# Token-shift feed-forward, Mamba selective-scan mixer, and a second feed-forward layer

A Trainium2 kernel in raw Bass, and a series of changes to it. Each change is traced through the code, then its result is given.

The kernel runs a feed-forward phase, a selective-scan mixer and another feed-forward phase, each as one block with a hand-written queue per engine and semaphores between the queues. The mixer handles chunks of T = 256 tokens, and each chunk is NU = 32 units: ND = 8 channel blocks of NG = 4 units, each unit holding SG = 4 states. In a unit ScalarE writes `da`, GpSimd writes `dbu`, VectorE scans into an `hp` slot and multiplies by C, GpSimd adds pairs of states, and TensorE sums the states into `ps_y`. The `AT` table and its lags place the projections of this chunk and the next into those units, and the projections rotate through the four `ps_m` banks under the waits of `bank_free`. `over_chunks` runs the 32 chunk bodies on each compute engine, with a prologue and an epilogue where the engine has one.

## The inputs

The reference program's inputs, by name, type and shape:

~~~text
L0_attn_inp: float32 [4, 2048, 512]
L0_attn_W_in: float32 [512, 2048]
L0_attn_conv_w: float32 [4, 1, 1024]
L0_attn_conv_b: float32 [1024]
L0_attn_W_x: float32 [1024, 32]
L0_attn_W_dt: float32 [1024, 1024]
L0_attn_b_dt: float32 [1024]
L0_attn_W_out: float32 [1024, 512]
L0_attn_A: float32 [1024, 16]
L0_attn_D: float32 [1024]
L0_ffn_W_r: float32 [512, 512]
L0_ffn_W_k: float32 [512, 512]
L0_ffn_W_v: float32 [512, 512]
L0_ffn_mu_r: float32 [512]
L0_ffn_mu_k: float32 [512]
~~~

## The kernel

This version passes the check below. Parts that the changes do not touch are left out, as marked.

~~~python
from contextlib import ExitStack
import concourse.bass as bass
from concourse import mybir
F32 = mybir.dt.float32
F32R = mybir.dt.float32r
ALU = mybir.AluOpType
ACT = mybir.ActivationFunctionType
P = 128
BATCH, SEQ, DM = 4, 2048, 512
DI, DS, KC = 1024, 16, 4
EPS = 1e-5
NB = DM // P
ND = DI // P
PAD_L, PAD_R = 1, 2
FT = 512
FJ = FT // P
FC = SEQ // FT
NX = FC
T = 256
TJ = T // P
TH = T + PAD_L + PAD_R
MC = SEQ // T
SG = 4
NG = DS // SG
NU = NG * ND
NH = 8
NM = 2
NL = 4
NA = 2
NP = 4
ROW = SEQ + PAD_L + PAD_R
TAIL = T + TH
def ffn_phase(nc, name, x_in, w_r, w_k, w_v, mu_r, mu_k, out, hT_pad=None):
    mixer = hT_pad is not None
    x_v = x_in.rearrange("b (c j p) d -> (b c) p j d", c=FC, p=P)
    out_v = out.rearrange("b (c j p) d -> (b c) p j d", c=FC, p=P)
    with ExitStack() as ctx:
        def sb(n, shape, dt=F32):
            return ctx.enter_context(nc.sbuf_tensor(f"{name}_{n}", shape, dt))
        def sem(n):
            return ctx.enter_context(nc.semaphore(f"{name}_{n}"))
        ident = sb("ident", [P, P])
        w_hi = sb("w_hi", [P, 3, NB, DM], F32R)
        w_lo = sb("w_lo", [P, 3, NB, DM], F32R)
        mu = sb("mu", [P, 2, NB])
        half = sb("half", [P, FJ])
        x = sb("x", [P, NX, FJ, DM])
        stats = sb("stats", [P, FJ, 6])
        mv = sb("mv", [P, 2, FJ, 2])
        ve = sb("ve", [P, 2, FJ])
        rstd = sb("rstd", [P, 2, FJ])
        mark = sb("mark", [P, 1])
        hx = sb("hx", [P, FJ, DM])
        xhT = sb("xhT", [P, 2, NB, FT + 1])
        dsh = sb("dsh", [P, NB, FT])
        mix = sb("mix", [P, NB, FT])
        xr_hi = sb("xr_hi", [P, NB, FT], F32R)
        xr_lo = sb("xr_lo", [P, NB, FT], F32R)
        xk_hi = sb("xk_hi", [P, NB, FT], F32R)
        xk_lo = sb("xk_lo", [P, NB, FT], F32R)
        ka = sb("ka", [P, NB, FT])
        ka_hi = sb("ka_hi", [P, NB, FT], F32R)
        ka_lo = sb("ka_lo", [P, NB, FT], F32R)
        rt = sb("rt", [P, FJ, DM])
        h2 = sb("h2", [P, FJ, DM]) if mixer else None
        h2T = sb("h2T", [P, NB, TAIL]) if mixer else None
        zpad = h2T
        w_nat = (rt, ka, dsh)
        ps_kr = [ctx.enter_context(nc.psum_tensor(f"{name}_ps_kr{n}", [P, 512], F32)) for n in range(2)]
        ps_v = [ctx.enter_context(nc.psum_tensor(f"{name}_ps_v{n}", [P, 512], F32)) for n in range(2)]
        ps_t = [ctx.enter_context(nc.psum_tensor(f"{name}_ps_t{n}", [P, 512], F32)) for n in range(2)]
# ... lines 72 to 106 left out
        def over_chunks(eng, prologue, body):
            if prologue:
                prologue()
            with eng.Fori(0, BATCH - 1) as b:
                for c in range(FC):
                    body(b, c, FC * b + c, 0)
            for c in range(FC):
                body(BATCH - 1, c, FC * (BATCH - 1) + c, FC - c)
        def norms_before_2(i, left):
            return 2 * i + 3 - {1: 2, 2: 1}.get(left, 0)
        @block.sync
        def _(sp):
            for n, w in enumerate((w_r, w_k, w_v)):
                sp.dma_start(w_nat[n][:, :, :], w.rearrange("(o p) c -> p o c", p=P)).then_inc(s_w, 16)
            for n, m in enumerate((mu_r, mu_k)):
                sp.dma_start(mu[:, n, :], m.rearrange("(o p) -> p o", p=P),
                             allow_slow_non_contiguous=True).then_inc(s_w, 16)
            for c in range(NX):
                sp.dma_start(x[:, c], x_v[c]).then_inc(s_x[c], 16)
            if mixer:
# ... lines 127 to 131 left out
                sp.dma_start(hT_pad[:, :, BATCH * ROW:], zpad[:, :, :]).then_inc(s_ht, 16)
            pads = (2 * BATCH + 1) * 16 if mixer else 0
            def body(b, c, i, left):
                sp.wait_ge(s_xs if mixer else s_x1, i + 1)
                sp.dma_start(out_v[i], x[:, c]).then_inc(s_out, 16)
                if left == 0:
                    sp.wait_ge(s_out, 16 * (i + 1))
                    sp.dma_start(x[:, c], x_v[i + NX]).then_inc(s_x[c], 16)
                if mixer:
                    sp.wait_ge(s_t2c, NB * (i + 1))
                    sp.dma_start(hT_pad[:, :, bass.ds(ROW * b + PAD_L + c * FT, FT)], h2T[:, :, 0:FT]).then_inc(s_ht, 16)
# ... lines 143 to 147 left out
        def _(pool):
# ... lines 149 to 155 left out
            def power(which, k):
                pool.wait_ge(s_ve, k + 1)
                nc.gpsimd.tensor_tensor(rstd[:, which], ve[:, which], half[:, :], ALU.pow).then_inc(s_rs, 1)
            def shift(i, slot):
                pool.wait_ge(s_tc, NB * (i + 1))
                pool.wait_ge(s_prev, i + 1)
                if not (isinstance(i, int) and i == 0):
                    pool.wait_ge(s_xr, i)
                nc.gpsimd.tensor_tensor(dsh[:, :, :], xhT[:, slot, :, 1:FT + 1], xhT[:, slot, :, 0:FT],
                                        ALU.subtract).then_inc(s_dsh, 1)
            def prologue():
                power(0, 0)
                shift(0, 0)
                power(0, 1)
                shift(1, 1)
                power(0, 2)
            def body(b, c, i, left):
                if left == 0 or left > 2:
                    shift(i + 2, c % 2)
                if mixer:
                    power(1, norms_before_2(i, left))
                    pool.wait_ge(s_h2, FJ * (i + 1))
                    nc.gpsimd.tensor_tensor(x[:, c], x[:, c], h2[:, :, :], ALU.add).then_inc(s_xs, 1)
                if left == 0 or left > 3:
                    power(0, norms_before_2(i, left) + 1 if mixer else i + 3)
# ... lines 181 to 183 left out
            def copy_weights():
                for g in range(3 * NB):
                    act.wait_ge(s_wt, g + 1)
                    nc.scalar.activation(w_hi[:, g // NB, g % NB, :], ps_t[g % 2][:, :], ACT.Copy).then_inc(s_wh, 1)
# ... lines 188 to 198 left out
            def high_xk(i):
                if not (isinstance(i, int) and i == 0):
                    act.wait_ge(s_kr, 2 * NB * i - NB)
                act.wait_ge(s_mk, NB * (i + 1))
                nc.scalar.activation(xk_hi[:, :, :], mix[:, :, :], ACT.Copy).then_inc(s_hi, 1)
            def high_xr(i):
                if not (isinstance(i, int) and i == 0):
                    act.wait_ge(s_kr, 2 * NB * i)
                act.wait_ge(s_mr, NB * (i + 1))
                nc.scalar.activation(xr_hi[:, :, :], mix[:, :, :], ACT.Copy).then_inc(s_hi, 1)
            def copy_k(i):
                for d in range(NB):
                    act.wait_ge(s_kr, 2 * NB * i + d + 1)
                    nc.scalar.activation(ka[:, d, :], ps_kr[d % 2][:, :], ACT.Relu).then_inc(s_kre, 1)
                    act.wait_ge(s_kre, 2 * NB * i + d + 1)
                    nc.scalar.activation(ka[:, d, :], ka[:, d, :], ACT.Square).then_inc(s_sq, 1)
                    act.wait_ge(s_sq, NB * i + d + 1)
                    nc.scalar.activation(ka_hi[:, d, :], ka[:, d, :], ACT.Copy).then_inc(s_relu, 1)
            def copy_r(i):
                if not (isinstance(i, int) and i == 0):
                    act.wait_ge(s_x1, i)
                for j in range(FJ):
                    act.wait_ge(s_kr, 2 * NB * i + NB + j + 1)
                    nc.scalar.activation(rt[:, j, :], ps_kr[j % 2][:, :], ACT.Tanh, scale=0.5).then_inc(s_kre, 1)
# ... lines 223 to 251 left out
        def _(dve):
            V = nc.vector
# ... lines 254 to 268 left out
            def norm1(i, slot, k, nth):
                dve.wait_ge(s_x[slot], 16 * nth)
                def free():
                    if not (isinstance(i, int) and i == 0):
                        dve.wait_ge(s_t, NB * i)
                norm(0, x[:, slot], hx, k, s_hx, free)
# ... lines 275 to 285 left out
            def mixed_k(i, slot):
                mixed(i, slot, 1, xk_lo, xk_hi, s_mk, s_xk)
            def mixed_r(i, slot):
                mixed(i, slot, 0, xr_lo, xr_hi, s_mr, s_xr)
            def split_k(i):
                for d in range(NB):
                    dve.wait_ge(s_relu, NB * i + d + 1)
                    V.tensor_tensor(ka_lo[:, d, :], ka[:, d, :], ka_hi[:, d, :].bitcast(F32),
                                    ALU.subtract).then_inc(s_ka, 1)
# ... lines 295 to 320 left out
                    def free():
                        if left in (1, 2):
                            dve.wait_ge(s_t2, NB * i)
                            dve.wait_ge(s_xs, i)
# ... lines 325 to 336 left out
        def _(pe):
            M = nc.tensor
            def turn_weights():
                for g in range(3 * NB):
                    if g >= 2:
                        pe.wait_ge(s_wc, g - 1)
                    for o in range(NB):
                        ins = M.transpose(ps_t[g % 2][:, o * P:(o + 1) * P],
                                          w_nat[g // NB][:, o, (g % NB) * P:(g % NB + 1) * P], ident[:, :])
                    ins.then_inc(s_wt, 1)
            def turn(i, src, ready, done, copied_before):
                pe.wait_ge(ready, FJ * (i + 1))
                for f in range(NB):
                    copied_before(f)
                    for j in range(FJ):
                        ins = M.transpose(ps_t[f % 2][:, j * P:(j + 1) * P], src[:, j, f * P:(f + 1) * P], ident[:, :])
                    ins.then_inc(done, 1)
# ... lines 354 to 375 left out
            def bank_free(n, first):
                if not (first and n < 2):
                    pe.wait_ge(s_kre, n - 1)
            def split_product(ps, terms):
                last = len(terms) - 1
                for n, (a_hi, a_lo, b_hi, b_lo) in enumerate(terms):
                    M.matmul(ps, a_hi, b_lo, start=(n == 0), stop=False)
                    M.matmul(ps, a_hi, b_hi, start=False, stop=False)
                    ins = M.matmul(ps, a_lo, b_hi, start=False, stop=(n == last))
                return ins
            def k_products(i):
                pe.wait_ge(s_xk, i + 1)
                for d in range(NB):
                    bank_free(2 * NB * i + d, isinstance(i, int) and i == 0 and d < 2)
                    o = slice(d * P, (d + 1) * P)
                    ins = split_product(ps_kr[d % 2][:, :], [
                        (w_hi[:, 1, f, o], w_lo[:, 1, f, o], xk_hi[:, f, :], xk_lo[:, f, :]) for f in range(NB)])
                    ins.then_inc(s_kr, 1)
            def r_products(i):
                pe.wait_ge(s_xr, i + 1)
                for j in range(FJ):
                    bank_free(2 * NB * i + NB + j, False)
                    t = slice(j * P, (j + 1) * P)
                    ins = split_product(ps_kr[j % 2][:, :], [
                        (xr_hi[:, f, t], xr_lo[:, f, t], w_hi[:, 0, f, :], w_lo[:, 0, f, :]) for f in range(NB)])
                    ins.then_inc(s_kr, 1)
            def v_products(i, c):
                pe.wait_ge(s_ka, NB * (i + 1))
                for j in range(FJ):
                    if j >= 2 or not (c == 0):
                        pe.wait_ge(s_vt, FJ * i + (j - 1 if j >= 2 else 0))
                    t = slice(j * P, (j + 1) * P)
                    ins = split_product(ps_v[j % 2][:, :], [
                        (ka_hi[:, d, t], ka_lo[:, d, t], w_hi[:, 2, d, :], w_lo[:, 2, d, :]) for d in range(NB)])
                    ins.then_inc(s_v, 1)
            def prologue():
                pe.wait_ge(s_id, 3)
                pe.wait_ge(s_w, 5 * 16)
                turn_weights()
                turn1(0)
                k_products(0)
                turn1(1)
                r_products(0)
# ... lines 419 to 429 left out
def bcast(ap, n):
    return ap.unsqueeze(1).to_broadcast([ap.shape[0], n, ap.shape[1]])
def mixer_phase(nc, hT_pad, xs_in, w_in, conv_w, conv_b, w_x, w_dt, b_dt, w_out, a_mat, d_vec, bc_dram, out):
    xs_v = xs_in.rearrange("b (c j p) d -> (b c) p j d", c=MC, p=P)
    out_v = out.rearrange("b (c j p) d -> (b c) p j d", c=MC, p=P)
    LAST = BATCH * MC - 1
    with ExitStack() as ctx:
        def sb(n, shape):
            return ctx.enter_context(nc.sbuf_tensor(f"mx_{n}", shape, F32))
        def sem(n):
            return ctx.enter_context(nc.semaphore(f"mx_{n}"))
# ... lines 441 to 454 left out
        en = sb("en", [P, 2, T])
        dl = sb("dl", [P, NL, T])
        du = sb("du", [P, 2, T])
        zs = sb("zs", [P, 2, T])
        gy = sb("gy", [P, 2, T])
        bs = sb("bs", [P, NG, SG, T])
        cs = sb("cs", [P, NG, SG, T])
        bc = sb("bc", [2 * DS, T])
        da = sb("da", [P, NA, SG, T])
        dbu = sb("dbu", [P, NM, SG, T])
        hp = sb("hp", [P, NH, SG, T])
        xo = sb("xo", [P, TJ, DM])
        ps_y = [ctx.enter_context(nc.psum_tensor(f"mx_ps_y{n}", [P, 512], F32)) for n in range(2)]
        ps_o = [ctx.enter_context(nc.psum_tensor(f"mx_ps_o{n}", [P, DM], F32)) for n in range(TJ)]
        ps_m = [ctx.enter_context(nc.psum_tensor(f"mx_ps_m{n}", [P, 512], F32)) for n in range(NP)]
# ... lines 470 to 477 left out
        s_pb = sem("bc_in_psum")
        s_pd = sem("dt_in_psum")
        s_po = sem("out_blocks_summed")
        s_c0 = sem("conv_tap0")
        s_cv = sem("conv_steps")
        s_cq = sem("conv_ready")
        s_ct = sem("conv_tanh")
        s_u = sem("u_ready")
        s_bc = sem("bc_copied")
        s_bcd = sem("bc_stored")
        s_bl = [sem(f"b_loaded{n}") for n in range(NG)]
        s_cl = [sem(f"c_loaded{n}") for n in range(NG)]
        s_abs = sem("dt_abs")
        s_rl = sem("dt_relu")
        s_en = sem("dt_exp")
        s_sp = sem("dt_log")
        s_dl = sem("delta_ready")
        s_du = sem("du_ready")
        s_m1 = sem("dbu_ready")
        s_da = sem("da_ready")
        s_sc = sem("scanned")
        s_m2 = sem("hc_ready")
        s_pr = sem("pairs_added")
        s_r = sem("states_summed")
        s_st = sem("state_kept")
        s_zt = sem("z_tanh")
        s_zs = sem("zs_ready")
        s_yd = sem("yd_ready")
        s_g = sem("gated")
        s_x = sem("xs_loaded")
        s_o = sem("out_ready")
        s_out = sem("out_stored")
        s_rst = sem("state_zeroed")
        block = ctx.enter_context(nc.Block())
        mean_w = hp[:, 0, 0, 0:P]
        AT = {
            "in": [n - NU for n in (0, 2, 5, 7, 10, 12, 15, 17)],
            "bc": [24 - NU],
            "dt": [NG * b - 2 * NG - 2 for b in range(ND)],
            "gate": [NG * b + 1 for b in range(ND)],
        }
        AT["dt0"] = [n - 1 for n in AT["dt"]]
        DT_EARLY = 4
        YG_AT = [NG * b + NG + 4 for b in range(ND)]
        OUT_AT = [n + 2 for n in YG_AT]
        EVAC_AT = [OUT_AT[-1] + 1]
        TAP, TANH, SILU = 2, 3, 3
        GATE, COPY = 2, 2
        RELU, EXP, ADD = 2, 2, 1
        LOG_AT = [AT["dt"][b] + 3 for b in range(1, ND, 2)]
        PAIR_LAG, SUM_LAG = 3, 4
        PAIRED = [n % NG != 0 for n in range(NU)]
        def due(units, n, i, lag=0):
            shifts = (1, 0) if is0(i) else (1, 0, -1)
            return [(b, s) for s in shifts for b, at in enumerate(units) if at + lag == n - NU * s]
        def is0(i):
            return isinstance(i, int) and i == 0
        order = []
        for n in range(NU):
            for kind, units in (("bc", "bc"), ("gate", "gate"), ("in", "in"), ("dt", "dt0")):
                order += [(kind, b, s) for b, s in due(AT[units], n, 0)]
        order.append(("skip", 0, 0))
        first_order = [(kind, b) for kind, units in (("in", "in"), ("bc", "bc"), ("dt", "dt0"))
                       for b, at in enumerate(AT[units]) if at < 0]
        def shift(kind, b):
            return 1 if AT["dt0" if kind == "dt" else kind][b] < 0 else 0
        def bank(kind, b, c, cp):
            s = shift(kind, b)
            if is0(c) and s:
                return ps_m[first_order.index((kind, b)) % NP]
            return ps_m[(len(first_order) + len(order) * ((cp - s) % 2) + order.index((kind, b, s))) % NP]
        def over_chunks(eng, prologue, body, sequence=None, epilogue=None):
            if prologue:
                prologue()
            if sequence:
                sequence(0)
            body(0, 0)
            body(1, 1)
            with eng.Fori(1, MC // 2) as c2:
                for par in range(2):
                    body(2 * c2 + par, par)
            with eng.Fori(1, BATCH) as b:
                if sequence:
                    sequence(b)
                with eng.Fori(0, MC // 2) as c2:
                    for par in range(2):
                        body(MC * b + 2 * c2 + par, par)
            if epilogue:
                epilogue()
        @block.sync
        def _(sp):
# ... lines 569 to 580 left out
            def load_hT(b, c, par):
                sp.dma_start(hT[:, par], hT_pad[:, :, bass.ds(ROW * b + T * c, TH)]).then_inc(s_ht[par], 16)
            def spread(g, dst, done, first):
                rows = bc_dram[first + SG * g:first + SG * (g + 1), :].rearrange("s t -> (s t)")
                sp.dma_start(dst[:, g].rearrange("p s t -> p (s t)"),
                             rows.unsqueeze(0).to_broadcast([P, SG * T])).then_inc(done[g], 16)
            def store_bc(i):
                sp.wait_ge(s_bc, 16 * (i + 1))
                sp.dma_start(bc_dram[:, :], bc[:, :]).then_inc(s_bcd, 16)
                sp.wait_ge(s_bcd, 16 * (i + 1))
            def chunk(i, par, b_next, c_next):
                if not is0(i):
                    sp.wait_ge(s_out, 16 * i)
                sp.dma_start(xo[:, :, :], xs_v[i]).then_inc(s_x, 16)
                store_bc(i + 1)
                for g in range(NG):
                    sp.wait_ge(s_m1, NU * i + NU - NG + g + 1)
                    spread(g, bs, s_bl, 0)
                    sp.wait_ge(s_m2, NU * i + NU - NG + g + 1)
                    spread(g, cs, s_cl, DS)
                    if g == 0:
# ... lines 602 to 607 left out
            store_bc(0)
            for g in range(NG):
                spread(g, bs, s_bl, 0)
                spread(g, cs, s_cl, DS)
            def last_pair(b):
                for par in range(2):
                    chunk(MC * b + MC - 2 + par, par, b + 1, par)
# ... lines 615 to 627 left out
        def _(pool):
            G = nc.gpsimd
# ... lines 630 to 634 left out
            def pairs(c, n):
                if PAIRED[n]:
                    k = n % NH
                    pool.wait_ge(s_m2, NU * c + n + 1)
                    G.tensor_tensor(hp[:, k, 0:2, :], hp[:, k, 0:2, :], hp[:, k, 2:4, :], ALU.add).then_inc(s_pr, 1)
            def body(i, par):
                for n in range(NU):
                    b, g = divmod(n, NG)
                    if g == 0:
                        pool.wait_ge(s_dl, ND * i + b + 1)
                        G.tensor_tensor(du[:, b % 2, :], dl[:, b % NL, :], u[:, par, b, :], ALU.mult).then_inc(s_du, 1)
                    if b == 0:
                        pool.wait_ge(s_bl[g], 16 * (i + 1))
                    if g == 0:
                        pool.wait_ge(s_du, ND * i + b + 1)
                    if not (is0(i) and n < NM):
                        pool.wait_ge(s_sc, 2 * NU * i + 2 * (n - NM + 1))
                    G.tensor_tensor(dbu[:, n % NM], bs[:, g], bcast(du[:, b % 2, :], SG), ALU.mult).then_inc(s_m1, 1)
                    if n >= PAIR_LAG:
                        pairs(i, n - PAIR_LAG)
                    elif not is0(i):
                        pairs(i - 1, NU + n - PAIR_LAG)
            over_chunks(pool, None, body, None, lambda: [pairs(LAST, n) for n in range(NU - PAIR_LAG, NU)])
        @block.scalar
        def _(act):
            A = nc.scalar
            def tap0(c, cp, b):
                act.wait_ge(s_pi, ND * c + b + 1)
                A.activation(u[:, cp, b, :], bank("in", b, c, cp)[:, 0:T], ACT.Identity, scale=cw[:, 0, b:b + 1],
                             bias=cb[:, b:b + 1]).then_inc(s_c0, 1)
            def conv_tanh(c, cp, b):
                act.wait_ge(s_cq, ND * c + b + 1)
                if b >= 2 or not is0(c):
                    act.wait_ge(s_u, ND * c + b - 1)
                A.activation(ct[:, b % 2, :], u[:, cp, b, :], ACT.Tanh).then_inc(s_ct, 1)
            def copy_bc(c, cp):
                act.wait_ge(s_pb, c + 1)
                if not is0(c):
                    act.wait_ge(s_bcd, 16 * c)
                A.activation(bc[:, :], bank("bc", 0, c, cp)[0:2 * DS, 0:T], ACT.Copy).then_inc(s_bc, 16)
            def relu(c, cp, b):
                ps = bank("dt", b, c, cp)[:, 0:T]
                act.wait_ge(s_pd, ND * c + b + 1)
                if b % 2 == 0 and not (is0(c) and b == 0):
                    act.wait_ge(s_dl, ND * c + b)
                A.activation(en[:, b % 2, :], ps, ACT.Abs, bias=bdt[:, b:b + 1]).then_inc(s_abs, 1)
                A.activation(dl[:, b % NL, :], ps, ACT.Relu, bias=bdt[:, b:b + 1]).then_inc(s_rl, 1)
            def exp_neg(c, b):
                act.wait_ge(s_abs, ND * c + b + 1)
                A.activation(en[:, b % 2, :], en[:, b % 2, :], ACT.Exp, scale=-1.0).then_inc(s_en, 1)
            def log(c, pair):
                act.wait_ge(s_en, ND * c + 2 * pair + 2)
                A.activation(en[:, :, :], en[:, :, :], ACT.Ln, bias=1.0).then_inc(s_sp, 1)
            def gate_tanh(c, cp, b):
                act.wait_ge(s_pz, ND * c + b + 1)
                if b >= 2 or not is0(c):
                    act.wait_ge(s_g, ND * c + b - 1)
                A.activation(zs[:, b % 2, :], bank("gate", b, c, cp)[:, 0:T], ACT.Tanh, scale=0.5).then_inc(s_zt, 1)
            def prologue():
                act.wait_ge(s_w, 16 * 9)
# ... lines 695 to 700 left out
                for b in range(ND):
                    if AT["dt"][b] + RELU < 0:
                        relu(0, 0, b)
                    if AT["dt"][b] + EXP < 0:
                        exp_neg(0, b)
                    if b % 2 and LOG_AT[b // 2] < 0:
                        log(0, b // 2)
                A.preload_act_table_set("exp_and_others")
            def body(i, par):
                for n in range(NU):
                    b, g = divmod(n, NG)
                    if g == 0:
                        act.wait_ge(s_dl, ND * i + b + 1)
                    for half in range(2):
                        if half == 0 and not (is0(i) and n < NA):
                            act.wait_ge(s_sc, 2 * NU * i + 2 * (n - NA + 1))
                        for k in range(2):
                            s = SG * g + 2 * half + k
                            ins = A.activation(da[:, n % NA, s % SG, :], dl[:, b % NL, :], ACT.Exp, scale=a_sb[:, b, s:s + 1])
                        ins.then_inc(s_da, 1)
                        if half == 0:
                            for bb, s in due(AT["in"], n, i, TAP):
                                tap0(i + s, (par + s) % 2, bb)
                            for bb, s in due(AT["dt"], n, i, RELU):
                                relu(i + s, (par + s) % 2, bb)
                            for pair, s in due(LOG_AT, n, i):
                                A.preload_act_table_set("natural_log_exp_and_others")
                                log(i + s, pair)
                    if due(LOG_AT, n, i):
                        A.preload_act_table_set("exp_and_others")
                    for bb, s in due(AT["gate"], n, i, GATE):
                        gate_tanh(i + s, (par + s) % 2, bb)
                    for bb, s in due(AT["in"], n, i, TANH):
                        conv_tanh(i + s, (par + s) % 2, bb)
                    for bb, s in due(AT["bc"], n, i, COPY):
                        copy_bc(i + s, (par + s) % 2)
                    for bb, s in due(AT["dt"], n, i, EXP):
                        exp_neg(i + s, bb)
            over_chunks(act, prologue, body)
        @block.vector
        def _(dve):
            V = nc.vector
# ... lines 743 to 754 left out
            def conv(c, cp, b, step):
                q = u[:, cp, b, :]
                if step == 1:
                    dve.wait_ge(s_c0, ND * c + b + 1)
                else:
                    dve.wait_ge(s_cv, (KC - 2) * (ND * c + b) + step - 1)
                V.scalar_tensor_tensor(out=q, in0=bank("in", b, c, cp)[:, step:step + T], scalar=cw[:, step, b:b + 1],
                                       in1=q, op0=ALU.mult, op1=ALU.add).then_inc(s_cq if step == KC - 1 else s_cv, 1)
            def silu(c, cp, b):
                dve.wait_ge(s_ct, ND * c + b + 1)
                q = u[:, cp, b, :]
                V.scalar_tensor_tensor(out=q, in0=ct[:, b % 2, :], scalar=1.0, in1=q,
                                       op0=ALU.add, op1=ALU.mult).then_inc(s_u, 1)
            def add_log(c, pair):
                d = dl[:, 2 * pair % NL:2 * pair % NL + 2, :]
                dve.wait_ge(s_sp, ND // 2 * c + pair + 1)
                V.tensor_tensor(d, d, en[:, :, :], ALU.add).then_inc(s_dl, 2)
            def gate(c, cp, b):
                dve.wait_ge(s_zt, ND * c + b + 1)
                z = zs[:, b % 2, :]
                V.scalar_tensor_tensor(out=z, in0=z, scalar=1.0, in1=bank("gate", b, c, cp)[:, 0:T],
                                       op0=ALU.add, op1=ALU.mult).then_inc(s_zs, 1)
            def gated(c, cp, b):
                y = gy[:, b % 2, :]
                dve.wait_ge(s_r, NU * c + NG * (b + 1))
                if b >= 2 or not is0(c):
                    dve.wait_ge(s_po, ND * c + b - 1)
                V.scalar_tensor_tensor(out=y, in0=u[:, cp, b, :], scalar=d_sb[:, b:b + 1],
                                       in1=ps_y[b % 2][:, 0:T], op0=ALU.mult, op1=ALU.add).then_inc(s_yd, 1)
                dve.wait_ge(s_zs, ND * c + b + 1)
                dve.wait_ge(s_yd, ND * c + b + 1)
                V.tensor_tensor(y, y, zs[:, b % 2, :], ALU.mult).then_inc(s_g, 1)
            def residual(c):
                dve.wait_ge(s_po, ND * (c + 1))
                dve.wait_ge(s_x, 16 * (c + 1))
                for j in range(TJ):
                    ins = V.tensor_tensor(xo[:, j, :], ps_o[j][:, :], xo[:, j, :], ALU.add)
                ins.then_inc(s_o, 1)
            def keep(c, n):
                b, g = divmod(n, NG)
                dve.wait_ge(s_sc, 2 * (NU * c + n + 1))
                V.tensor_copy(hst[:, b, SG * g:SG * (g + 1)], hp[:, n % NH, :, T - 1]).then_inc(s_st, 1)
            def times_c(c, n):
                b, g = divmod(n, NG)
                if b == 0:
                    dve.wait_ge(s_cl[g], 16 * (c + 1))
                h = hp[:, n % NH]
                dve.wait_ge(s_st, NU * c + n + 1)
                V.tensor_tensor(h, h, cs[:, g], ALU.mult).then_inc(s_m2, 1)
            def scans(i, n, half):
                b, g = divmod(n, NG)
                dve.wait_ge(s_da, 2 * (NU * i + n) + half + 1)
                for k in range(2):
                    s = 2 * half + k
                    ins = V.tensor_tensor_scan(hp[:, n % NH, s, :], da[:, n % NA, s, :], dbu[:, n % NM, s, :],
                                               hst[:, b, SG * g + s:SG * g + s + 1], ALU.mult, ALU.add)
                ins.then_inc(s_sc, 1)
            def prologue():
                weights()
                for b in range(ND):
                    for step in range(1, KC):
                        conv(0, 0, b, step)
                    silu(0, 0, b)
                for pair, at in enumerate(LOG_AT):
                    if at + ADD < 0:
                        add_log(0, pair)
            seq = {}
            def sequence(b):
                if not is0(b):
                    dve.wait_ge(s_st, NU * MC * b)
                V.memset(hst[:, :, :], 0.0).then_inc(s_rst, 1)
                seq["now"] = b
            def finish(i, par, n):
                for b, s in due(AT["in"], n, i, SILU):
                    silu(i + s, (par + s) % 2, b)
                for b, s in due(AT["gate"], n, i, GATE):
                    gate(i + s, (par + s) % 2, b)
                for pair, s in due(LOG_AT, n, i, ADD):
                    add_log(i + s, pair)
                for b, s in due(YG_AT, n, i):
                    gated(i + s, (par + s) % 2, b)
                for _, s in due(EVAC_AT, n, i):
                    residual(i + s)
            def body(i, par):
                for n in range(NU):
                    steps = [[] for _ in range(KC)]
                    for b, s in due(AT["in"], n, i, TAP):
                        for step in range(1, KC):
                            steps[step].append(lambda b=b, s=s, step=step: conv(i + s, (par + s) % 2, b, step))
                    if n == 0:
                        if not is0(i):
                            dve.wait_ge(s_st, NU * i)
                        dve.wait_ge(s_rst, seq["now"] + 1)
                    dve.wait_ge(s_m1, NU * i + n + 1)
                    if not (is0(i) and n < NH):
                        dve.wait_ge(s_r, NU * i + n - NH + 1)
                    scans(i, n, 0)
                    if n > 0:
                        keep(i, n - 1)
                    for step in steps[1]:
                        step()
                    scans(i, n, 1)
                    for step in steps[2]:
                        step()
                    if n > 0:
                        times_c(i, n - 1)
                    elif not is0(i):
                        times_c(i - 1, NU - 1)
                    for step in steps[3]:
                        step()
                    finish(i, par, n)
                keep(i, NU - 1)
            def epilogue():
                times_c(LAST, NU - 1)
                for b, at in enumerate(YG_AT):
                    if at >= NU:
                        gated(LAST, LAST % 2, b)
                residual(LAST)
            over_chunks(dve, prologue, body, sequence, epilogue)
        @block.tensor
        def _(pe):
            M = nc.tensor
            def evacuated(kind, b, c):
                if kind == "in":
                    pe.wait_ge(s_cq, ND * c + b + 1)
                elif kind == "bc":
                    pe.wait_ge(s_bc, 16 * (c + 1))
                elif kind == "dt":
                    pe.wait_ge(s_rl, ND * c + b + 1)
                else:
                    pe.wait_ge(s_zs, ND * c + b + 1)
            def bank_free(kind, b, c):
                s = shift(kind, b)
                if is0(c) and s:
                    at = first_order.index((kind, b)) - NP
                    if at >= 0:
                        evacuated(*first_order[at], 0)
                    else:
                        pe.wait_ge(s_cen, 2 * DI // 512)
                    return
                i, at = c - s, order.index((kind, b, s)) - NP
                if at < 0 and is0(i):
                    evacuated(*first_order[at], 0)
                    return
                if order[at][0] == "skip":
                    at -= NP
                evacuated(order[at][0], order[at][1], i + order[at][2] - (1 if at < 0 else 0))
            def input_product(c, cp, b):
                bank_free("in", b, c)
                if b == 0:
                    pe.wait_ge(s_ht[cp], 8 * (c - cp) + 16)
                ps = bank("in", b, c, cp)
                for f in range(NB):
                    ins = M.matmul(ps[:, 0:TH], w_in_sb[:, f, b * P:(b + 1) * P], hT[:, cp, f, :],
                                   start=(f == 0), stop=(f == NB - 1))
                ins.then_inc(s_pi, 1)
            def gate_product(c, cp, b):
                bank_free("gate", b, c)
                ps = bank("gate", b, c, cp)
                for f in range(NB):
                    ins = M.matmul(ps[:, 0:T], w_in_sb[:, f, DI + b * P:DI + (b + 1) * P], hT[:, cp, f, PAD_L:PAD_L + T],
                                   start=(f == 0), stop=(f == NB - 1))
                ins.then_inc(s_pz, 1)
            def bc_product(c, cp):
                bank_free("bc", 0, c)
                pe.wait_ge(s_u, ND * (c + 1))
                for k in range(ND):
                    ins = M.matmul(bank("bc", 0, c, cp)[0:2 * DS, 0:T], w_x_sb[:, k, :], u[:, cp, k, :],
                                   start=(k == 0), stop=(k == ND - 1))
                ins.then_inc(s_pb, 1)
            def dt_products(c, cp, b, ks):
                if ks[0] == 0:
                    bank_free("dt", b, c)
                    pe.wait_ge(s_u, ND * (c + 1))
                for k in ks:
                    ins = M.matmul(bank("dt", b, c, cp)[:, 0:T], w_dt_sb[:, k, b * P:(b + 1) * P],
                                   u[:, cp, k, :], start=(k == 0), stop=(k == ND - 1), skip_group_check=True)
                if ks[-1] == ND - 1:
                    ins.then_inc(s_pd, 1)
            def out_product(c, b):
                pe.wait_ge(s_g, ND * c + b + 1)
                if b == 0 and not is0(c):
                    pe.wait_ge(s_o, c)
                for j in range(TJ):
                    ins = M.matmul(ps_o[j][:, :], gy[:, b % 2, j * P:(j + 1) * P], w_out_sb[:, b, :],
                                   start=(b == 0), stop=(b == ND - 1), skip_group_check=True)
                ins.then_inc(s_po, 1)
            def sum_states(c, n):
                b, g = divmod(n, NG)
                if g == 0 and (b >= 2 or not is0(c)):
                    pe.wait_ge(s_yd, ND * c + b - 1)
                if PAIRED[n]:
                    pe.wait_ge(s_pr, sum(PAIRED) * c + sum(PAIRED[:n + 1]))
                else:
                    pe.wait_ge(s_m2, NU * c + n + 1)
                states = SG // 2 if PAIRED[n] else SG
                for k in range(states):
                    ins = M.matmul(ps_y[b % 2][:, 0:T], ident[:, :], hp[:, n % NH, k, :],
                                   start=(g == 0 and k == 0), stop=(g == NG - 1 and k == states - 1),
                                   skip_group_check=True)
                ins.then_inc(s_r, 1)
            def prologue():
# ... lines 957 to 965 left out
                pe.wait_ge(s_prep, 3)
                for kind, b in first_order:
                    if kind == "in":
                        input_product(0, 0, b)
                    elif kind == "bc":
                        bc_product(0, 0)
                    else:
                        dt_products(0, 0, b, range(ND))
            def body(i, par):
                for n in range(NU):
                    for b, s in due(OUT_AT, n, i):
                        out_product(i + s, b)
                    for b, s in due(AT["dt"], n, i):
                        if not (is0(i + s) and shift("dt", b)):
                            dt_products(i + s, (par + s) % 2, b, range(DT_EARLY, ND))
                    for b, s in due(AT["bc"], n, i):
                        bc_product(i + s, (par + s) % 2)
                    for b, s in due(AT["gate"], n, i):
                        gate_product(i + s, (par + s) % 2, b)
                    for b, s in due(AT["in"], n, i):
                        input_product(i + s, (par + s) % 2, b)
                    for b, s in due(AT["dt0"], n, i):
                        dt_products(i + s, (par + s) % 2, b, range(DT_EARLY))
                    if n >= SUM_LAG:
                        sum_states(i, n - SUM_LAG)
                    elif not is0(i):
                        sum_states(i - 1, NU + n - SUM_LAG)
            def epilogue():
                for n in range(NU, NU + NG + SUM_LAG + 2):
                    for b, at in enumerate(OUT_AT):
                        if at == n:
                            out_product(LAST, b)
                    if n - SUM_LAG < NU:
                        sum_states(LAST, n - SUM_LAG)
            over_chunks(pe, prologue, body, None, epilogue)
def program(nc, inp, w_in, conv_w, conv_b, w_x, w_dt, b_dt, w_out, a_mat, d_vec, w_r, w_k, w_v, mu_r, mu_k, out):
    xs = nc.dram_tensor("xs_scratch", (BATCH, SEQ, DM), F32).ap()
    x2 = nc.dram_tensor("x2_scratch", (BATCH, SEQ, DM), F32).ap()
    hT_pad = nc.dram_tensor("hT_scratch", (P, NB, BATCH * ROW + TAIL), F32).ap()
    bc_dram = nc.dram_tensor("bc_scratch", (2 * DS, T), F32).ap()
    ffn_phase(nc, "f1", inp, w_r, w_k, w_v, mu_r, mu_k, xs, hT_pad)
    mixer_phase(nc, hT_pad, xs, w_in, conv_w, conv_b, w_x, w_dt, b_dt, w_out, a_mat, d_vec, bc_dram, x2)
    ffn_phase(nc, "f2", x2, w_r, w_k, w_v, mu_r, mu_k, out)
_INS = ["L0_attn_inp", "L0_attn_W_in", "L0_attn_conv_w", "L0_attn_conv_b", "L0_attn_W_x", "L0_attn_W_dt",
        "L0_attn_b_dt", "L0_attn_W_out", "L0_attn_A", "L0_attn_D", "L0_ffn_W_r", "L0_ffn_W_k", "L0_ffn_W_v",
        "L0_ffn_mu_r", "L0_ffn_mu_k"]
def kernel(**inputs):
# ... lines 1013 to 1017 left out
    for name in _INS:
        a = np.ascontiguousarray(inputs[name])
        arrays[f"in_{name}"] = a
        args.append(nc.dram_tensor(f"in_{name}", a.shape, mybir.dt.from_np(a.dtype), kind="ExternalInput").ap())
    args.append(nc.dram_tensor("out_dram", (BATCH, SEQ, DM), F32, kind="ExternalOutput").ap())
    program(nc, *args)
    r = run_bass_kernel_spmd(nc, [arrays], core_ids=[0])
    return r.results[0]["out_dram"]
~~~

## The check

Each version is built for the chip and then run in the instruction-level simulator with its race detector on. The run must end, and the outputs must be finite and agree with the reference within bounds. A version can fail by a data race (a PSUM bank conflict among them), a semaphore race, a deadlock, NaN or inf, wrong values, a read of memory that it has not written, or a refusal by the build. The simulator fills memory that was never written with NaN and refuses most reads of bytes that still belong to an earlier tile.

## Change 1, to the kernel above

This one passes the check and is taken as given; a later change starts from it.

~~~diff
--- before.py
+++ after.py
@@ -815,9 +815,7 @@
                     for step in range(1, KC):
                         conv(0, 0, b, step)
                     silu(0, 0, b)
-                for pair, at in enumerate(LOG_AT):
-                    if at + ADD < 0:
-                        add_log(0, pair)
+                add_log(0, 0)
             seq = {}
             def sequence(b):
                 if not is0(b):
@@ -829,7 +827,7 @@
                     silu(i + s, (par + s) % 2, b)
                 for b, s in due(AT["gate"], n, i, GATE):
                     gate(i + s, (par + s) % 2, b)
-                for pair, s in due(LOG_AT, n, i, ADD):
+                for pair, s in due(LOG_AT, n, i):
                     add_log(i + s, pair)
                 for b, s in due(YG_AT, n, i):
                     gated(i + s, (par + s) % 2, b)
@@ -886,9 +884,9 @@
             def bank_free(kind, b, c):
                 s = shift(kind, b)
                 if is0(c) and s:
-                    at = first_order.index((kind, b)) - NP
-                    if at >= 0:
-                        evacuated(*first_order[at], 0)
+                    at = first_order.index((kind, b))
+                    if at >= 2:
+                        evacuated(*first_order[at - 2], 0)
                     else:
                         pe.wait_ge(s_cen, 2 * DI // 512)
                     return
~~~

## Change 2, to the kernel above

~~~diff
--- before.py
+++ after.py
@@ -519,14 +519,14 @@
         AT["dt0"] = [n - 1 for n in AT["dt"]]
         DT_EARLY = 4
         YG_AT = [NG * b + NG + 4 for b in range(ND)]
-        OUT_AT = [n + 2 for n in YG_AT]
+        OUT_AT = [n + 1 for n in YG_AT]
         EVAC_AT = [OUT_AT[-1] + 1]
         TAP, TANH, SILU = 2, 3, 3
         GATE, COPY = 2, 2
         RELU, EXP, ADD = 2, 2, 1
         LOG_AT = [AT["dt"][b] + 3 for b in range(1, ND, 2)]
-        PAIR_LAG, SUM_LAG = 3, 4
-        PAIRED = [n % NG != 0 for n in range(NU)]
+        PAIR_LAG, SUM_LAG = 2, 4
+        PAIRED = [n % NG != 2 for n in range(NU)]
         def due(units, n, i, lag=0):
             shifts = (1, 0) if is0(i) else (1, 0, -1)
             return [(b, s) for s in shifts for b, at in enumerate(units) if at + lag == n - NU * s]
~~~

The change issues `out_product` one unit earlier, runs `pairs` at a lag of two units, and leaves the third unit of each block unpaired instead of the first. Two things are to be checked: whether `out_product` waits only for a `gated` whose `s_r` needs sums the tensor engine has already issued, and whether `pairs` and `sum_states` agree on the `s_pr` count for every unit.

`OUT_AT` becomes 4b+9 while `YG_AT` stays 4b+8. `out_product(c, b)` waits for `s_g` at ND*c+b+1, which `gated(c, b)` raises in vector unit 4b+8. `gated` waits for `s_r` at NU*c+4(b+1), the sums of units 0 to 4b+3. With `SUM_LAG` 4, the sum of unit 4b+3 stands in tensor unit 4b+7, ahead of `out_product`. With NH = 8 the scans of unit 4b+8 need sums only through unit 4b, issued in tensor unit 4b+4. In the epilogue the sum of unit 31 stands at n = 35 and the last `out_product` at n = 37. The wait can be met.

`PAIRED` is true for 24 units of 32. `pairs` raises `s_pr` once for each, in unit order, in Pool unit n+2. `sum_states` stands in tensor unit n+4 and waits for `sum(PAIRED) * c + sum(PAIRED[:n + 1])`, which includes its own unit: 1 and 2 for units 0 and 1, 3 for unit 3. Unit 2 has no `pairs`; it waits for `s_m2` and adds all four states. The counts agree in every chunk.

Verdict: it passes the check.

Result: the version passed the check.

## Change 3, on top of change 2

~~~diff
--- before.py
+++ after.py
@@ -23,10 +23,10 @@
 SG = 4
 NG = DS // SG
 NU = NG * ND
-NH = 8
+NH = 4
 NM = 2
 NL = 4
-NA = 2
+NA = 4
 NP = 4
 ROW = SEQ + PAD_L + PAD_R
 TAIL = T + TH
@@ -511,9 +511,9 @@
         block = ctx.enter_context(nc.Block())
         mean_w = hp[:, 0, 0, 0:P]
         AT = {
-            "in": [n - NU for n in (0, 2, 5, 7, 10, 12, 15, 17)],
+            "in": [n - NU for n in (1, 3, 5, 7, 9, 11, 13, 15)],
             "bc": [24 - NU],
-            "dt": [NG * b - 2 * NG - 2 for b in range(ND)],
+            "dt": [NG * b - 3 * NG for b in range(ND)],
             "gate": [NG * b + 1 for b in range(ND)],
         }
         AT["dt0"] = [n - 1 for n in AT["dt"]]
@@ -521,12 +521,12 @@
         YG_AT = [NG * b + NG + 4 for b in range(ND)]
         OUT_AT = [n + 1 for n in YG_AT]
         EVAC_AT = [OUT_AT[-1] + 1]
-        TAP, TANH, SILU = 2, 3, 3
+        TAP, TANH, SILU = 2, 4, 4
         GATE, COPY = 2, 2
         RELU, EXP, ADD = 2, 2, 1
         LOG_AT = [AT["dt"][b] + 3 for b in range(1, ND, 2)]
         PAIR_LAG, SUM_LAG = 2, 4
-        PAIRED = [n % NG != 2 for n in range(NU)]
+        PAIRED = [n % NG != 0 for n in range(NU)]
         def due(units, n, i, lag=0):
             shifts = (1, 0) if is0(i) else (1, 0, -1)
             return [(b, s) for s in shifts for b, at in enumerate(units) if at + lag == n - NU * s]
~~~

The change shrinks `hp` to four slots, widens `da` to four, moves the input and `dt` products, lengthens `TANH` and `SILU`, and unpairs each block's first unit. Two things are to be checked: whether the `s_u` wait in `dt_products` can be met without a scan whose `s_r` wait needs a later `sum_states`, and whether `relu` refills a `dl` slot only after its readers finish.

The last input product is at 15-32 = -17, and `SILU` = 4 puts `silu(1, 1, 7)` in `finish` of vector unit 19 of chunk 0. `AT["dt0"][0]` is -13, so tensor unit 19 issues `dt_products(1, 1, 0, range(DT_EARLY))`, whose wait on `s_u` asks for ND*2 = 16. Chunk 0 gave 8 and the seven earlier blocks give 15. `sum_states(0, 15)` follows in the same tensor unit.

Before its scans vector unit 19 runs `dve.wait_ge(s_r, NU * i + n - NH + 1)`, which is 16 with NH = 4. Tensor units 4 to 18 raise 15. The tensor queue needs the last `silu`; that stands behind the scans; the scans need sum 15; that stands behind the tensor wait. The circle is closed.

`relu(1, 1, 1)` in unit 26 refills `dl` slot 1, last read by the exps of unit 23. Its `s_sc` wait, 46 with NA = 4, covers units through 22. That second fault lies beyond unit 19, so the deadlock is met first.

Verdict: it deadlocks.

Result: the version deadlocked.

~~~text
DeadlockException: Deadlock detected!
simulate(): machine quiescent with 47 timeline(s) still parked — deadlock:
  core 0 I-12923: parked on DeviceAcquire { device: Engine { engine: PE, component: WAIT_STAGE }, role: OTHER, parts: DeviceParts { mask: 65535, mode: 0 } }
  core 0 I-12923: parked on SemWait { wait: SyncWait { sync_type: semaphore, id: 153, ant_name: Some("mx_u_ready"), wait_mode: sem_ge_imm, wait_value: Some(16), wait_reg: None }, receive_overhead_ns: 29 }
  core 0 I-12924: parked on DeviceAcquire { device: Engine { engine: PE, component: WAIT_STAGE }, role: OTHER, parts: DeviceParts { mask: 65535, mode: 0 } }
  core 0 I-12925: parked on DeviceAcquire { device: Engine { engine: PE, component: WAIT_STAGE }, role: OTHER, parts: DeviceParts { mask: 65535, mode: 0 } }
[cut]
~~~

## Change 4, on top of change 2

~~~diff
--- before.py
+++ after.py
@@ -514,7 +514,7 @@
             "in": [n - NU for n in (0, 2, 5, 7, 10, 12, 15, 17)],
             "bc": [24 - NU],
             "dt": [NG * b - 2 * NG - 2 for b in range(ND)],
-            "gate": [NG * b + 1 for b in range(ND)],
+            "gate": [NG * b + 0 for b in range(ND)],
         }
         AT["dt0"] = [n - 1 for n in AT["dt"]]
         DT_EARLY = 4
@@ -526,7 +526,7 @@
         RELU, EXP, ADD = 2, 2, 1
         LOG_AT = [AT["dt"][b] + 3 for b in range(1, ND, 2)]
         PAIR_LAG, SUM_LAG = 2, 4
-        PAIRED = [n % NG != 2 for n in range(NU)]
+        PAIRED = [n % NG != 0 for n in range(NU)]
         def due(units, n, i, lag=0):
             shifts = (1, 0) if is0(i) else (1, 0, -1)
             return [(b, s) for s in shifts for b, at in enumerate(units) if at + lag == n - NU * s]
~~~

The change issues each gate product one unit earlier and leaves the first unit of each block unpaired instead of the third. Two things are to be checked: whether `bank_free` still waits for the last reader of each `ps_m` bank under the new `order`, and whether `gate_tanh` overwrites a `zs` slot only after the `gated` two blocks earlier has read it.

`order` has 26 entries, the last being "skip", and `first_order` has 12. Banks rotate by four, and `bank_free` waits on the entry four back. Gate 1 in unit 4 waits for `s_zs` of gate 0, raised in vector unit 2; `dt` block 0 of the next chunk, unit 21, waits for gate 4, vector unit 18. Index 3, input 1, meets "skip" at -1 and moves to -5, gate 6 of the chunk before, the bank's true last user. In chunk 0, indices 0 to 3 take `first_order[-4]` to `first_order[-1]`, the holders of banks 0 to 3. `s_zs`, `s_cq`, `s_rl` and `s_bc` are raised by each product's last reader, so every bank is free when refilled.

`gate_tanh(c, b)` now runs in unit 4b+2 and waits for `s_g` at ND*c+b-1. That count includes `gated(c, b-2)`, whose final multiply reads the slot in vector unit 4b, two units earlier. Blocks 0 and 1 of a later chunk wait in the same way for blocks 6 and 7.

The unpaired first unit adds four states after `s_m2`; the other three wait for their own `s_pr` count.

Verdict: it passes the check.

Result: the version passed the check.

## Change 5, on top of change 4

~~~diff
--- before.py
+++ after.py
@@ -23,10 +23,10 @@
 SG = 4
 NG = DS // SG
 NU = NG * ND
-NH = 8
+NH = 4
 NM = 2
 NL = 4
-NA = 2
+NA = 4
 NP = 4
 ROW = SEQ + PAD_L + PAD_R
 TAIL = T + TH
@@ -511,17 +511,17 @@
         block = ctx.enter_context(nc.Block())
         mean_w = hp[:, 0, 0, 0:P]
         AT = {
-            "in": [n - NU for n in (0, 2, 5, 7, 10, 12, 15, 17)],
+            "in": [n - NU for n in (1, 3, 5, 7, 9, 11, 13, 15)],
             "bc": [24 - NU],
-            "dt": [NG * b - 2 * NG - 2 for b in range(ND)],
-            "gate": [NG * b + 0 for b in range(ND)],
+            "dt": [NG * b - 3 * NG for b in range(ND)],
+            "gate": [NG * b + 1 for b in range(ND)],
         }
         AT["dt0"] = [n - 1 for n in AT["dt"]]
         DT_EARLY = 4
         YG_AT = [NG * b + NG + 4 for b in range(ND)]
         OUT_AT = [n + 1 for n in YG_AT]
         EVAC_AT = [OUT_AT[-1] + 1]
-        TAP, TANH, SILU = 2, 3, 3
+        TAP, TANH, SILU = 2, 4, 4
         GATE, COPY = 2, 2
         RELU, EXP, ADD = 2, 2, 1
         LOG_AT = [AT["dt"][b] + 3 for b in range(1, ND, 2)]
@@ -893,12 +893,14 @@
                         pe.wait_ge(s_cen, 2 * DI // 512)
                     return
                 i, at = c - s, order.index((kind, b, s)) - NP
-                if at < 0 and is0(i):
-                    evacuated(*first_order[at], 0)
-                    return
                 if order[at][0] == "skip":
                     at -= NP
-                evacuated(order[at][0], order[at][1], i + order[at][2] - (1 if at < 0 else 0))
+                if at >= 0:
+                    evacuated(order[at][0], order[at][1], i + order[at][2])
+                elif is0(i):
+                    evacuated(*first_order[at], 0)
+                else:
+                    evacuated(order[at][0], order[at][1], i - 1 + order[at][2])
             def input_product(c, cp, b):
                 bank_free("in", b, c)
                 if b == 0:
~~~

The change resizes `hp` and `da` to four slots, moves the input, `dt` and gate products, lengthens `TANH` and `SILU`, and reorders the cases in `bank_free`. Two things are to be checked: whether the `s_u` wait in `dt_products` can be met without a `sum_states` queued behind it, and whether the first chunk's `bank_free` names the latest `first_order` holder of each bank.

`silu(1, 1, 7)` falls at 15-32+4 = -13, vector unit 19 of chunk 0. Tensor unit 19 waits there for `s_u` at 16 in `dt_products(1, 1, 0, ...)`, with `sum_states(0, 15)` queued behind. The scans of vector unit 19 stand before that `silu` and need `s_r` at 19-4+1 = 16, which includes sum 15. This circle would close in unit 19.

`first_order` has 13 entries, since `dt0` is negative for blocks 0 to 3. Entry 12, `dt` block 3, holds `ps_m[0]`. `order` begins gate 0, in 0, in 1, `dt` 4, so block 4 has index 3 and bank (13+3) % 4 = 0. Its `at` is -1, "skip", which becomes -5 before `is0(i)` is asked. `first_order[-5]` is the bc product, so the wait is on `s_bc`. The strongest `s_rl` wait before it, for in 1, is 3; block 3's `relu` raises the fourth.

In tensor unit 3 block 4's first matmul therefore writes `ps_m[0]` with nothing ordering it after `relu(0, 0, 3)` in ScalarE unit 2, which reads that bank. Unit 3 comes before unit 19, so the race is met first.

Verdict: it fails with a data race.

Result: the version failed with a data race.

~~~text
PsumBankConflict: PSUM bank conflict (core 0): PE WRITE(mx_ps_m0) and the earlier Activation READ(mx_ps_m0) both use PSUM bank 4, partitions 0-31, and nothing orders them: the earlier instruction is Activation instruction #483 and engine PE is only synchronized with Activation instructions through #470. Two engines may not access one 2048-byte PSUM bank within the same 32-partition quadrant at the same time, reads included and whether or not their bytes overlap (here partitions 0-127 on Activation and 0-127 on PE): the bank is one single-ported RAM per partition and the hardware does not arbitrate. On trn2 the NEFF runs to completion and NRT reports TRAINIUM_NC_ERROR_TYPE_PSUM_COLLISION (NRT_EXEC_COMPLETED_WITH_ERR, code 1004), a colliding read can return corrupted data and a colliding Activation or DVE write is mostly dropped; measured for every pairing of a PE write, an Activation read or write and a DVE read or write in one block, clean across quadrants and across banks. Order the two with a semaphore wait, or put them on different banks. (neuron-cc's scheduler fences such pairs, in a pass concourse does not run; Tile serializes the accesses to each PSUM bank.)
[cut]
~~~

## Change 6, on top of change 2

~~~diff
--- before.py
+++ after.py
@@ -517,7 +517,7 @@
             "gate": [NG * b + 1 for b in range(ND)],
         }
         AT["dt0"] = [n - 1 for n in AT["dt"]]
-        DT_EARLY = 4
+        DT_EARLY = 3
         YG_AT = [NG * b + NG + 4 for b in range(ND)]
         OUT_AT = [n + 1 for n in YG_AT]
         EVAC_AT = [OUT_AT[-1] + 1]
@@ -526,7 +526,7 @@
         RELU, EXP, ADD = 2, 2, 1
         LOG_AT = [AT["dt"][b] + 3 for b in range(1, ND, 2)]
         PAIR_LAG, SUM_LAG = 2, 4
-        PAIRED = [n % NG != 2 for n in range(NU)]
+        PAIRED = [n % NG != 0 for n in range(NU)]
         def due(units, n, i, lag=0):
             shifts = (1, 0) if is0(i) else (1, 0, -1)
             return [(b, s) for s in shifts for b, at in enumerate(units) if at + lag == n - NU * s]
~~~

The change puts three rather than four terms of `dt_products` into the early part and leaves the first unit of each block unpaired instead of the third. Two things are to be checked: whether the `s_pr` count `sum_states` waits for covers the `pairs` of its own unit, and whether both parts of `dt_products` accumulate all eight terms in one undisturbed bank.

`PAIRED` is now false at units 4b and true at the other 24 of a chunk. `pairs(c, n)` runs in Pool unit n+2, in unit order, and adds one to `s_pr` per paired unit. `sum_states(c, n)` stands in tensor unit n+4 and waits for 24c plus `sum(PAIRED[:n + 1])`: 1, 2, 3 for units 1, 2, 3, and 4 for unit 5. The slice ends at n inclusive, so the count is reached only by the unit's own `pairs`. Units 4b wait for `s_m2` at NU*c+n+1 and add four states; the group starts there at k = 0 and stops in unit 4b+3 at k = 1.

`range(3)` and `range(3, 8)` cover terms 0 to 7 once each. `start` is on term 0, and `s_pd` follows term 7. The early part ends the `ps_m` products of its tensor unit, and the late part comes after only `sum_states`, which writes `ps_y`. The next product in that bank is four entries on in `order` and waits for `s_rl`, raised after `relu` has waited for `s_pd`. The bank stays undisturbed.

Verdict: it passes the check.

Result: the version passed the check.

## Change 7, on top of change 6

~~~diff
--- before.py
+++ after.py
@@ -517,7 +517,7 @@
             "gate": [NG * b + 1 for b in range(ND)],
         }
         AT["dt0"] = [n - 1 for n in AT["dt"]]
-        DT_EARLY = 3
+        DT_EARLY = 4
         YG_AT = [NG * b + NG + 4 for b in range(ND)]
         OUT_AT = [n + 1 for n in YG_AT]
         EVAC_AT = [OUT_AT[-1] + 1]
~~~

The change sets `DT_EARLY` from three to four, so the early and late parts of `dt_products` take four terms each. Two things are to be checked: whether the two parts cover all eight terms once, with `start` on the first and `s_pd` raised after the last, and whether the `ps_m` bank stays untouched by other products between the parts.

The early call passes `range(DT_EARLY)`, now terms 0 to 3, and the late call `range(DT_EARLY, ND)`, terms 4 to 7. `start=(k == 0)` falls in the early part and `stop=(k == ND - 1)` in the late one. `ins.then_inc(s_pd, 1)` runs only when `ks[-1] == ND - 1`, so each block raises `s_pd` once, after term 7. In chunk 0 blocks 0 to 2 have negative `dt0` (-11, -7, -3) and take `range(ND)` in the prologue; their `AT["dt"]` is negative too, so their late part falls in no unit of the body. The terms are complete.

`bank` takes kind, block, chunk and parity, so both parts write the same `ps_m`. `AT["dt0"]` is one unit before `AT["dt"]`. In the early unit the `dt0` loop is the last to write a `ps_m` bank, followed by `sum_states` on `ps_y`. The next unit has no `out_product` and opens with the late part. The bank's next user stands four entries later in `order` and waits for `s_rl`; `relu` raises that only after `s_pd`. Nothing touches the bank between the parts.

Verdict: it passes the check.

Result: the version passed the check.

## Change 8, on top of change 6

~~~diff
--- before.py
+++ after.py
@@ -23,10 +23,10 @@
 SG = 4
 NG = DS // SG
 NU = NG * ND
-NH = 8
+NH = 4
 NM = 2
 NL = 4
-NA = 2
+NA = 4
 NP = 4
 ROW = SEQ + PAD_L + PAD_R
 TAIL = T + TH
@@ -511,17 +511,17 @@
         block = ctx.enter_context(nc.Block())
         mean_w = hp[:, 0, 0, 0:P]
         AT = {
-            "in": [n - NU for n in (0, 2, 5, 7, 10, 12, 15, 17)],
+            "in": [n - NU for n in (0, 2, 4, 6, 8, 10, 12, 14)],
             "bc": [24 - NU],
-            "dt": [NG * b - 2 * NG - 2 for b in range(ND)],
+            "dt": [NG * b - 3 * NG for b in range(ND)],
             "gate": [NG * b + 1 for b in range(ND)],
         }
         AT["dt0"] = [n - 1 for n in AT["dt"]]
-        DT_EARLY = 3
+        DT_EARLY = 4
         YG_AT = [NG * b + NG + 4 for b in range(ND)]
         OUT_AT = [n + 1 for n in YG_AT]
         EVAC_AT = [OUT_AT[-1] + 1]
-        TAP, TANH, SILU = 2, 3, 3
+        TAP, TANH, SILU = 2, 4, 4
         GATE, COPY = 2, 2
         RELU, EXP, ADD = 2, 2, 1
         LOG_AT = [AT["dt"][b] + 3 for b in range(1, ND, 2)]
~~~

The change resizes `hp` and `da` to four slots, moves the input and `dt` products, lengthens `TANH` and `SILU`, and splits `dt_products` evenly. Two things are to be checked: whether the last `silu` before the `s_u` wait in `dt_products` needs only sums already issued under `NH = 4`, and whether `relu` refills a `dl` slot, with `NL = 4`, only after `du` has read it.

The last input product at 14-32 and `SILU` = 4 put its `silu` in vector unit 18; `dt_products` waits for it in tensor unit 19. The scans of unit 18 need `s_r` for units 0 to 14, and the sum of unit 14 ends tensor unit 18. That wait can be met.

`relu(0, 0, 5)` runs in ScalarE unit 20-12+2 = 10 and writes `dl` slot 5 % 4 = 1, block 1's slot. The `s_sc` wait of unit 10, with NA = 4, is 2*(10-4+1) = 14, the scans of units 0 to 6. They lie behind `dbu` of unit 4 and so behind `du` of block 1: that reader is finished.

The exps of units 4 to 7 read the slot too. Unit 7 is outside the wait. `relu` takes its `s_dl` wait only for even blocks, and `conv_tanh` in unit 8 waits for a convolution of vector unit 6. So the last exp of unit 7 has no wait between it and the overwrite of `dl`: a race. On a chip ten exps stand between, and ACTIVATEs overlap by about 93 ns (the Trainium skill, "ScalarE: Activation LUTs"), so the read would be over; the race detector still demands the wait.

Verdict: it fails with a data race.

Result: the version failed with a data race.

~~~text
RaceCondition: Single-core race (core 0)
WRITE(mx_dl) without proper synchronization with prior op READ(mx_dl) which is Activation instruction #516, but this WRITE is only synchronized with Activation instructions through #510.
Prior Instruction I-5740 : ACT Activation out=[dt.float32@mx_da_set+3840:[[4096, 128], [1, 256]]] in=[dt.float32@mx_dl_set+256:[[1024, 128], [1, 256]], 0, dt.float32@mx_a_set+31:[[128, 128], [1, 1]], 0] func=ActivationFunctionType.Exp  update:S[mx_da_ready]++1
Current Instruction I-5766 : ACT Activation out=[dt.float32@mx_dl_set+256:[[1024, 128], [1, 256]]] in=[dt.float32@mx_ps_m0_set:[[512, 128], [1, 256]], dt.float32@mx_bdt_set+5:[[8, 128], [1, 1]], 1, 0] func=ActivationFunctionType.Relu  update:S[mx_dt_relu]++1
~~~

## Change 9, on top of change 2

~~~diff
--- before.py
+++ after.py
@@ -23,10 +23,10 @@
 SG = 4
 NG = DS // SG
 NU = NG * ND
-NH = 8
+NH = 4
 NM = 2
-NL = 4
-NA = 2
+NL = 8
+NA = 4
 NP = 4
 ROW = SEQ + PAD_L + PAD_R
 TAIL = T + TH
@@ -511,9 +511,9 @@
         block = ctx.enter_context(nc.Block())
         mean_w = hp[:, 0, 0, 0:P]
         AT = {
-            "in": [n - NU for n in (0, 2, 5, 7, 10, 12, 15, 17)],
+            "in": [n - NU for n in (0, 2, 4, 6, 8, 10, 12, 14)],
             "bc": [24 - NU],
-            "dt": [NG * b - 2 * NG - 2 for b in range(ND)],
+            "dt": [NG * b - 3 * NG for b in range(ND)],
             "gate": [NG * b + 1 for b in range(ND)],
         }
         AT["dt0"] = [n - 1 for n in AT["dt"]]
@@ -521,12 +521,12 @@
         YG_AT = [NG * b + NG + 4 for b in range(ND)]
         OUT_AT = [n + 1 for n in YG_AT]
         EVAC_AT = [OUT_AT[-1] + 1]
-        TAP, TANH, SILU = 2, 3, 3
+        TAP, TANH, SILU = 2, 4, 4
         GATE, COPY = 2, 2
         RELU, EXP, ADD = 2, 2, 1
         LOG_AT = [AT["dt"][b] + 3 for b in range(1, ND, 2)]
         PAIR_LAG, SUM_LAG = 2, 4
-        PAIRED = [n % NG != 2 for n in range(NU)]
+        PAIRED = [n % NG != 0 for n in range(NU)]
         def due(units, n, i, lag=0):
             shifts = (1, 0) if is0(i) else (1, 0, -1)
             return [(b, s) for s in shifts for b, at in enumerate(units) if at + lag == n - NU * s]
@@ -893,12 +893,14 @@
                         pe.wait_ge(s_cen, 2 * DI // 512)
                     return
                 i, at = c - s, order.index((kind, b, s)) - NP
-                if at < 0 and is0(i):
-                    evacuated(*first_order[at], 0)
-                    return
                 if order[at][0] == "skip":
                     at -= NP
-                evacuated(order[at][0], order[at][1], i + order[at][2] - (1 if at < 0 else 0))
+                if at >= 0:
+                    evacuated(order[at][0], order[at][1], i + order[at][2])
+                elif is0(i):
+                    evacuated(*first_order[at], 0)
+                else:
+                    evacuated(order[at][0], order[at][1], i - 1 + order[at][2])
             def input_product(c, cp, b):
                 bank_free("in", b, c)
                 if b == 0:
~~~

The change resizes `hp`, `da` and `dl`, moves the input and `dt` products, lengthens `TANH` and `SILU`, unpairs each block's first unit, and reorders the cases in `bank_free`. Two things are to be checked: whether the first chunk's `bank_free` names the latest `first_order` holder of each bank, and whether the `s_u` wait in `dt_products` can be met without a `sum_states` queued behind it.

`dt0` is -13, -9, -5, -1 for blocks 0 to 3, so `first_order` has 13 entries, and entry 12, `dt` block 3, holds `ps_m[12 % 4]`, bank 0. `order` begins in 0, gate 0, in 1, `dt` 4, and block 4 at index 3 takes bank (13+3) % 4 = 0. `bank_free` computes `at` = -1, meets "skip" and makes it -5 before `is0(i)` is tested. `first_order[-5]` is entry 8, the bc product, so the tensor engine waits for `s_bc` and not for block 3's `s_rl` at 4. In 1 just before waited for `s_rl` at 3 only.

In tensor unit 3 block 4's early terms go into `ps_m[0]`, with `start` on the first. `relu(0, 0, 3)` reads that bank with Abs and Relu in ScalarE unit 2, after an `s_pd` of 4 that the prologue raised. Nothing orders these reads and the new matmuls, so the write can collide with Abs or replace block 3's sums.

The last `silu` falls in vector unit 18, whose scans need sums through unit 14, issued by tensor unit 18. The `s_u` wait of unit 19 can be met. The unordered use of bank 0 decides.

Verdict: it fails with a data race.

Result: the version failed with a data race.

~~~text
PsumBankConflict: PSUM bank conflict (core 0): Activation READ(mx_ps_m0) and the earlier PE WRITE(mx_ps_m0) both use PSUM bank 4, partitions 0-31, and nothing orders them: the earlier instruction is PE instruction #2966 and engine Activation is only synchronized with PE instructions through #2956. Two engines may not access one 2048-byte PSUM bank within the same 32-partition quadrant at the same time, reads included and whether or not their bytes overlap (here partitions 0-127 on PE and 0-127 on Activation): the bank is one single-ported RAM per partition and the hardware does not arbitrate. On trn2 the NEFF runs to completion and NRT reports TRAINIUM_NC_ERROR_TYPE_PSUM_COLLISION (NRT_EXEC_COMPLETED_WITH_ERR, code 1004), a colliding read can return corrupted data and a colliding Activation or DVE write is mostly dropped; measured for every pairing of a PE write, an Activation read or write and a DVE read or write in one block, clean across quadrants and across banks. Order the two with a semaphore wait, or put them on different banks. (neuron-cc's scheduler fences such pairs, in a pass concourse does not run; Tile serializes the accesses to each PSUM bank.)
[cut]
~~~

## Change 10, on top of change 1

~~~diff
--- before.py
+++ after.py
@@ -519,14 +519,14 @@
         AT["dt0"] = [n - 1 for n in AT["dt"]]
         DT_EARLY = 4
         YG_AT = [NG * b + NG + 4 for b in range(ND)]
-        OUT_AT = [n + 2 for n in YG_AT]
+        OUT_AT = [n + 1 for n in YG_AT]
         EVAC_AT = [OUT_AT[-1] + 1]
         TAP, TANH, SILU = 2, 3, 3
         GATE, COPY = 2, 2
         RELU, EXP, ADD = 2, 2, 1
         LOG_AT = [AT["dt"][b] + 3 for b in range(1, ND, 2)]
-        PAIR_LAG, SUM_LAG = 3, 4
-        PAIRED = [n % NG != 0 for n in range(NU)]
+        PAIR_LAG, SUM_LAG = 2, 4
+        PAIRED = [n % NG != 3 for n in range(NU)]
         def due(units, n, i, lag=0):
             shifts = (1, 0) if is0(i) else (1, 0, -1)
             return [(b, s) for s in shifts for b, at in enumerate(units) if at + lag == n - NU * s]
~~~

The change issues `out_product` one unit earlier, runs `pairs` at a lag of two units, and leaves the last unit of each block unpaired instead of the first. Two things are to be checked: whether `out_product` waits only for a `gated` whose `s_r` needs sums already issued, and whether `sum_states` waits for the right `s_pr` or `s_m2` count and stops each group on its last state.

`gated(c, b)` stays in vector unit 4b+8, and `out_product(c, b)` moves to tensor unit 4b+9. The `s_g` it awaits needs `s_r` at NU*c+4(b+1). The last of those sums, unit 4b+3, stands in tensor unit 4b+7. `gated` also needs `s_po` at ND*c+b-1, from the `out_product` in tensor unit 4b+1. With NH = 8 the scans of vector unit 4b+8 need sums through unit 4b, tensor unit 4b+4. In the epilogue sum 31 is at n = 35, in front of the last `out_product` at 37. Every sum needed is already queued.

`PAIRED` is false for units 4b+3. `pairs` raises `s_pr` in Pool unit n+2 for the other 24, and `sum_states` waits for 24c plus 3b+g+1 for g below 3, its own unit included. Unit 4b+3 waits for `s_m2` at NU*c+n+1, which `times_c` raises in the following vector unit. It has `states` = 4, so `stop` falls at g = 3 and k = 3; `start` is at g = 0, k = 0. Each state enters `ps_y` once, as a pair or singly, and the group closes on the last.

Verdict: it passes the check.

Result: the version passed the check.

## Change 11, on top of change 10

~~~diff
--- before.py
+++ after.py
@@ -517,7 +517,7 @@
             "gate": [NG * b + 1 for b in range(ND)],
         }
         AT["dt0"] = [n - 1 for n in AT["dt"]]
-        DT_EARLY = 4
+        DT_EARLY = 5
         YG_AT = [NG * b + NG + 4 for b in range(ND)]
         OUT_AT = [n + 1 for n in YG_AT]
         EVAC_AT = [OUT_AT[-1] + 1]
@@ -526,7 +526,7 @@
         RELU, EXP, ADD = 2, 2, 1
         LOG_AT = [AT["dt"][b] + 3 for b in range(1, ND, 2)]
         PAIR_LAG, SUM_LAG = 2, 4
-        PAIRED = [n % NG != 3 for n in range(NU)]
+        PAIRED = [n % NG != 0 for n in range(NU)]
         def due(units, n, i, lag=0):
             shifts = (1, 0) if is0(i) else (1, 0, -1)
             return [(b, s) for s in shifts for b, at in enumerate(units) if at + lag == n - NU * s]
~~~

The change puts five rather than four terms of `dt_products` into the early part and leaves the first unit of each block unpaired instead of the last. Two things are to be checked: whether the `s_pr` count `sum_states` waits for covers the `pairs` of its own unit, and whether the two parts of `dt_products` accumulate all eight terms in one undisturbed bank.

`PAIRED[n]` is now `n % NG != 0`. Pool runs `pairs(c, n)` in its unit n+2 in unit order, and only 24 units a chunk raise `s_pr`. `sum_states(c, n)` in tensor unit n+4 waits for `sum(PAIRED) * c + sum(PAIRED[:n + 1])`. For units 1, 2, 3 this is 24c+1, 24c+2, 24c+3, and for unit 31 it is 24c+24; each value is reached by that unit's own `pairs`. Unit 4b waits for `s_m2` instead and adds four states, with `start` at its k = 0; unit 4b+3 adds two and stops at k = 1.

The early part has terms 0 to 4 and the late part 5 to 7. Term 0 carries `start`; `s_pd` is raised after term 7 only. Both parts ask `bank` with the same arguments. Between them the tensor queue holds only `sum_states` on `ps_y`, because no `out_product` falls in the late unit, the `dt0` loop is the last `ps_m` writer of its unit and the late loop the first of the next. The bank's next product waits for `s_rl`, which `relu` raises after waiting for `s_pd`. All eight terms meet in one accumulation.

Verdict: it passes the check.

Result: the version passed the check.
